# A change to a kernel

A Trainium2 kernel in raw Bass. Each change is traced through the code before it is run; then its result is given, and at the end why.

## The inputs

From the reference program:

~~~python
kernel_name = 'mk_macaron_d1_jaxref_r8_44e826'
~~~

The reference program's inputs, by name, type and shape:

~~~text
L0_attn_x: float32 [1, 2048, 128]
L0_attn_Wq: float32 [128, 128]
L0_attn_bq: float32 [128]
L0_attn_Wk: float32 [128, 128]
L0_attn_bk: float32 [128]
L0_attn_Wv: float32 [128, 128]
L0_attn_bv: float32 [128]
L0_attn_Wo: float32 [128, 128]
L0_attn_bo: float32 [128]
L0_ffn_ln1_w: float32 [128]
L0_ffn_ln2_w: float32 [128]
L0_ffn_wq: float32 [128, 128]
L0_ffn_wk: float32 [128, 64]
L0_ffn_wv: float32 [128, 64]
L0_ffn_wo: float32 [128, 128]
L0_ffn_router_w: float32 [128, 8]
L0_ffn_w_gate: float32 [8, 128, 448]
L0_ffn_w_up: float32 [8, 128, 448]
L0_ffn_w_down: float32 [8, 448, 128]
~~~

## The kernel

This version passes the check below. Parts that the changes do not touch are left out, as marked.

~~~python
import numpy as np
import concourse.bass as bass
from concourse import mybir
F32 = mybir.dt.float32
BF16 = mybir.dt.bfloat16
I32 = mybir.dt.int32
ALU = mybir.AluOpType
ACT = mybir.ActivationFunctionType
AX = mybir.AxisListType
T, D = 2048, 128
TT = T // 128
H, HD = 16, 8
HPG = 4
NG = H // HPG
# ... lines 15 to 22 stand in the diff
SCALE = float(1.0 / np.sqrt(np.float32(HD)))
MASKED = -1e30
ONES = float(np.array([0x3F803F80], np.uint32).view(np.float32)[0])
LN_EPS, RMS_EPS = 1e-5, 1e-6
W_Q, W_QR, W_K, W_KR, W_V = range(5)
V_LN1, V_BV, V_BO, V_LN2 = range(4)
# ... lines 29 to 35 stand in the diff
XR, OR = 8, 4
def core_schedule():
    chunks = []
    for g in range(NG):
        chunks += [(g, c) for c in range(NC)]
    todo = []
# ... lines 42 to 50 stand in the diff
    hop = 215.0
    pe = dve = act = 0.0
    banks = [0.0] * MB
    turn = done = 0
    split_due, late, ready = [], [], {}
    operands = [0.0, 0.0] + [float("inf")] * (NG - 2)
    def run_late(bank):
        nonlocal pe, dve
        kind, j, at = late.pop(0)
        pe = max(pe, at, banks[bank]) + (900 if kind == "project" else 450)
        dve = max(dve, pe + hop) + {"normalise": 500, "turn": 650, "project": 2600}[kind]
        banks[bank] = dve + hop - (2000 if kind == "project" else 0)
        events.append((kind, j))
        c = j if kind != "normalise" else chunks[j][1]
        if kind == "normalise" and chunks[j][0] == NG - 1:
            late.insert(0, ("turn", c, dve + hop))
        elif kind == "turn":
            late.insert(0, ("project", c, dve + hop))
    def fill(until, now, limit=0.0):
        nonlocal pe, dve, turn, done
        forced = until is not None
        bank = turn % MB
        limit = max(limit, pe)
        if split_due and (max(split_due[0][1], banks[bank]) <= limit or
# ... lines 75 to 96 stand in the diff
            if final:
                dve += 180
                split_due.append((j, dve + hop))
        turn += 1
        return True
    def main(start, length, now):
        nonlocal pe
        while fill(None, now, start) and pe < start:
            pass
# ... lines 106 to 111 stand in the diff
            g, c = chunks[j]
# ... lines 113 to 124 stand in the diff
                    operands[g + 1] = pe + 25000
        if s:
# ... lines 127 to 138 stand in the diff
        turn += 1
    return chunks, events, pe
def macaron_kernel(nc, x_in, w5, b4, vecs, wo_w, rope, router, w_gate, w_up, w_down, out):
    def sb(name, shape, dt=F32):
        return nc.alloc_sbuf_tensor(name, shape, dt)
# ... lines 144 to 151 stand in the diff
    onat = sb("onat", [128, TT, D])
    arena = sb("arena", [128, 11 * CH])
    hn = onat
    def tmp(n):
        return arena[:, n * CH:(n + 1) * CH]
    otf = sb("otf", [128, 2, CH])
    rec = sb("rec", [128, 2, CH])
    w5s = otf[:, :, :].rearrange("p a t -> p (a t)")[:, 0:5 * D].rearrange("p (w d) -> p w d", w=5)
# ... lines 160 to 166 left out
    pay = arena[:, 0:TOPK * TT * ROW].rearrange("p (k t c) -> p k t c", k=TOPK, c=ROW)
    xr0 = TOPK * TT * ROW
    xring = arena[:, xr0:xr0 + XR * ROW].rearrange("p (b c) -> p b c", b=XR)
# ... lines 170 to 177 left out
    before = sb("before", [128, E, E])
    inti = sb("inti", [128, NSLOT + TT], I32)
    rw = sb("rw", [128, NSLOT * E])
    cnt = sb("cnt", [128, 4, E])
    posf = sb("posf", [128, TOPK, TT])
    posi = sb("posi", [128, TOPK, TT], I32)
# ... lines 184 to 191 stand in the diff
    mv = sb("mv", [128, TT, 2])
    rst = sb("rst", [128, 4, TT])
# ... lines 194 to 200 stand in the diff
    ps = nc.alloc_psum_tensor("ps", [128, 8, CH], F32)
    pflat = probs[:, :, :, :].rearrange("p a h t -> p (a h t)")
    sgb = [pflat[:, i * CH:i * CH + M] for i in (0, 1)]
    acb = [pflat[:, i * CH:i * CH + M] for i in (2, 3)]
    atb = [pflat[0:MR, i * CH:(i + 1) * CH].rearrange("p (c t) -> p c t", c=MC) for i in (4, 5)]
    qsplit = nc.dram_tensor("qsplit", [3, 128, T], BF16, kind="Internal").ap()
    ksplit = nc.dram_tensor("ksplit", [5, 128, T], BF16, kind="Internal").ap()
    guard = nc.dram_tensor("guard", [MD, 3, 16, 128], BF16, kind="Internal").ap()
    sent = nc.dram_tensor("sent", [NSLOT * 128, ROW], F32, kind="Internal").ap()
    results = nc.dram_tensor("results", [TOPK * T, D], F32, kind="Internal").ap()
    weights_loaded = nc.alloc_semaphore("weights_loaded")
    sems = []
    def sem(name):
        s = nc.alloc_semaphore(name)
        sems.append(s)
        return s
    x_loaded = sem("x_loaded")
    const_ready = sem("const_ready")
    dve_s = sem("dve_s")
    pool_s = sem("pool_s")
# ... lines 221 to 230 left out
    part1_ready = sem("part1_ready")
    part2_ready = sem("part2_ready")
    values_projected = sem("values_projected")
# ... lines 234 to 240 stand in the diff
    scores_ready = sem("scores_ready")
    probs_ready = sem("probs_ready")
    masked = sem("masked")
    values_weighted = sem("values_weighted")
    filler_ready = sem("filler_ready")
    filler_used = sem("filler_used")
    maxima_ready = sem("maxima_ready")
    guard_split = sem("guard_split")
    guard_ready = [sem(f"guard_ready{k}") for k in range(MD)]
    guard_stored = [sem(f"guard_stored{k}") for k in range(MD)]
    output_copied = sem("output_copied")
# ... lines 252 to 278 left out
    results_loaded = [sem(f"results_loaded{c}") for c in range(NC)]
# ... lines 280 to 283 left out
    chunks, events, _ = core_schedule()
    def group_end(g):
        return HPG * sum(TPC * (c + 1) for gg, c in chunks if gg <= g)
    pbuf = [arena[:, 8 * CH:11 * CH][:, k * 3 * CH // 2:(k + 1) * 3 * CH // 2] for k in (0, 1)]
    pbuf.append(rec[:, :, :].rearrange("p a t -> p (a t)")[:, 0:3 * CH // 2])
    def parts(i):
        return pbuf[i % PB].bitcast(BF16).rearrange("p (l t) -> p l t", l=3)
    def stored(i):
        return sum(32 if k % 2 else 16 for k in range(i % PB, i + 1, PB))
# ... lines 293 to 308 stand in the diff
            sp.dma_start(xs[:, :, :], x_in.rearrange("(t p) d -> p t d", p=128)).then_inc(x_loaded, 16)
# ... lines 310 to 320 stand in the diff
            pool.iota(inti[:, NSLOT:], pattern=[[128, TT]], base=0, channel_multiplier=0).then_inc(pool_s, 1)
            pool.iota(rowid[:, :, :], pattern=[[T, TOPK], [128, TT]], base=0, channel_multiplier=1).then_inc(pool_s, 1)
            pool.memset(padrow[:, :], 0.0).then_inc(pool_s, 1)
            pool.memset(below[:, :], 0.0).then_inc(pool_s, 1)
            pool.memset(ones[:, :], 1.0).then_inc(pool_s, 1)
            pool.memset(before[:, :, :], 0.0).then_inc(pool_s, 1)
            pool.wait_ge(pool_s, n + 8)
            pool.iota(padrow[:, D + 1:D + 2].bitcast(I32), pattern=[[0, 1]], base=TOPK * T,
                      channel_multiplier=1).then_inc(const_ready, 1)
            pool.affine_select(out=below[:, :], in_=below[:, :], compare_op=ALU.is_ge, fill=1.0,
                               base=0, pattern=[[-1, 128]], channel_multiplier=1).then_inc(const_ready, 1)
            pool.affine_select(out=before[:, :, :], in_=before[:, :, :], compare_op=ALU.is_ge, fill=1.0,
# ... lines 333 to 349 stand in the diff
        with nc.Block() as block:
            @block.sync
            def _(sp):
# ... lines 353 to 357 left out
                sp.dma_start(wos[:, :], wo_w[one].rearrange("o p d -> (o p) d")).then_inc(params_loaded, 16)
                sp.dma_start(rtab, rope[one].rearrange("o p a t -> (o p) a t")).then_inc(params_loaded, 16)
                def load_first(c):
# ... lines 361 to 367 stand in the diff
                    sp.dma_start(qsplit[:, :, cols].rearrange("l p t -> p l t"), parts(2 * c)).then_inc(parts_stored[2 * c % PB], 16)
                    sp.wait_ge(part2_ready, 2 * c + 2)
                    sp.dma_start(ksplit[0:3, :, cols].rearrange("l p t -> p l t"),
                                 parts(2 * c + 1)).then_inc(parts_stored[(2 * c + 1) % PB], 16)
                    sp.dma_start(ksplit[3:5, :, cols].rearrange("l p t -> p l t"),
# ... lines 373 to 375 left out
                load_first(NC - 1)
                load_operands(sp, 1, slice(0, T), group_loaded[1])
# ... lines 378 to 380 left out
                for ev in events:
                    if ev[0] == "maxout":
                        j = ev[1]
# ... lines 384 to 394 stand in the diff
                                sp.dma_start(dst, src).then_inc(weights_loaded, 16)
                        elif j == BULK + len(bulk):
                            sp.dma_start(sent.rearrange("(j p) c -> p j c", p=128),
# ... lines 398 to 404 stand in the diff
            def _(dve):
                n = [0]
                def link(ins):
                    n[0] += 1
                    ins.then_inc(dve_s, 1)
                    dve.wait_ge(dve_s, n[0])
# ... lines 411 to 419 left out
                for t in range(TT):
                    ins = dve.tensor_scalar(x1[:, t, :], xs[:, t, :], mv[:, t, 0:1], rst[:, 0, t:t + 1],
                                            ALU.subtract, ALU.mult)
# ... lines 423 to 430 left out
                with dve.If(layer == 1):
                    dve.memset(rst[:, 3, :], 1.0).then_inc(dve_s, 1)
                with dve.If(layer != 1):
                    dve.tensor_copy(rst[:, 3, :], rst[:, 1, :]).then_inc(dve_s, 1)
                n[0] += 1
                dve.wait_ge(dve_s, n[0])
                dve.wait_ge(params_loaded, 80)
                def norms(c):
                    for t in range(TPC * c, TPC * (c + 1)):
                        ins = dve.tensor_scalar(x1[:, t, :], xs[:, t, :], mv[:, t, 0:1], rst[:, 0, t:t + 1],
                                                ALU.subtract, ALU.mult)
# ... lines 442 to 447 left out
                def remainder(i):
                    dve.wait_ge(part0_ready, i + 1)
                    dve.tensor_tensor(tmp(6 + i % 2), tmp(4 + i % 2), parts(i)[:, 0, :], ALU.subtract).then_inc(remainder_ready, 1)
                for c in range(NC):
                    cols = slice(c * CH, (c + 1) * CH)
                    for which in (0, 1):
# ... lines 454 to 456 left out
                        for k in (0, 1):
                            dve.wait_ge(projected, 2 * i + k + 1)
                            dve.scalar_tensor_tensor(tmp(2 * (i % 2) + k), ps[:, 2 + 2 * which + k, :],
                                                     b4s[:, 2 * which + k:2 * which + k + 1], rtab[:, k, cols],
# ... lines 461 to 465 left out
                    if c + 2 < NC:
                        norms(c + 2)
                    dve.wait_ge(values_projected, c + 1)
                    dve.tensor_tensor(vv[:, TPC * c:TPC * (c + 1), :, 0:HD],
                                      ps[:, 6 + c % 2, :].rearrange("p (t h d) -> p t h d", t=TPC, h=H),
                                      vbc[:, V_BV:V_BV + 1, :].rearrange("p o (h d) -> p o h d", h=H).broadcast_to(
                                          [128, TPC, H, HD]), ALU.add).then_inc(values_ready, 1)
                dve.wait_ge(part2_ready, 2 * NC - 2)
# ... lines 474 to 480 stand in the diff
                    n[0] += 1
                    ins.then_inc(dve_core_s, 1)
                    dve.wait_ge(dve_core_s, n[0])
# ... lines 484 to 498 stand in the diff
                            if j >= MD:
                                dve.wait_ge(guard_split, j - MD + 1)
                            dve.tensor_reduce(mx[:, j % MD, :], mpart[:, j % MD, :, :, 0:c + 1].rearrange("p h q c -> p (h q) c"), axis=AX.X,
                                              op=ALU.max, negate=True).then_inc(maxima_ready, 1)
# ... lines 503 to 516 stand in the diff
                        turned = ps[:, bank, :].rearrange("p (q h r) -> p q h r", q=TPC, r=32)
                        link(dve.reciprocal(rden[:, :, :, :], turned[:, :, :, HD:HD + 1]))
                        dve.tensor_tensor(
                            onat[:, TPC * c:TPC * (c + 1), 32 * g:32 * g + 32].rearrange("p q (h i) -> p q h i", i=HD),
                            turned[:, :, :, 0:HD], rden[:, :, :, :].broadcast_to([128, TPC, HPG, HD]),
                            ALU.mult).then_inc(filler_used, 1)
                        dve.wait_ge(filler_used, mi)
                        dve.engine_nop().then_inc(output_normalised, 1)
                    elif kind == "turn":
                        c = ev[1]
                        dve.tensor_copy(hT[:, c * CH:(c + 1) * CH], ps[:, bank, :]).then_inc(filler_used, 1)
                    elif kind == "project":
                        c = ev[1]
                        rows = slice(TPC * c, TPC * (c + 1))
                        y = rec[:, 0, :].rearrange("p (t d) -> p t d", d=D)
                        dve.tensor_tensor(y, ps[:, bank, :].rearrange("p (t d) -> p t d", d=D),
                                          vbc[:, V_BO:V_BO + 1, :].broadcast_to([128, TPC, D]),
                                          ALU.add).then_inc(filler_used, 1)
                        dve.wait_ge(filler_used, mi)
                        with dve.If(layer == 1):
                            dve.tensor_tensor(xs[:, rows, :], xs[:, rows, :], y, ALU.add).then_inc(residual_added, 1)
                        with dve.If(layer != 1):
                            dve.tensor_tensor(x1[:, rows, :], x1[:, rows, :], y, ALU.add).then_inc(residual_added, 1)
                        dve.wait_ge(residual_added, c + 1)
                        for k in range(TPC):
                            t = TPC * c + k
                            ins = dve.tensor_tensor_reduce(rec[:, 1, k * D:(k + 1) * D], x1[:, t, :], x1[:, t, :],
                                                           1.0, 0.0, ALU.mult, ALU.add, rst[:, 2, t:t + 1])
# ... lines 545 to 553 stand in the diff
                                       ALU.subtract).then_inc(part2_ready, 1)
                for i in range(2 * NC):
                    pool.wait_ge(terms_ready, 2 * i + 2)
# ... lines 557 to 561 left out
                        third(i - 1)
                third(2 * NC - 1)
# ... lines 564 to 581 stand in the diff
                act.activation(rst[:, 0, :], rst[:, 0, :], ACT.Sqrt).then_inc(roots_ready, 1)
                act.wait_ge(variance_ready, 2)
                act.activation(rst[:, 1, :], rst[:, 1, :], ACT.Sqrt).then_inc(roots_ready, 1)
                def second(i):
                    act.wait_ge(remainder_ready, i + 1)
                    act.activation(parts(i)[:, 1, :], tmp(6 + i % 2), ACT.Copy).then_inc(part1_ready, 1)
                def turned(c):
                    act.wait_ge(tokens_turned, c + 1)
                    act.activation(hT[:, c * CH:(c + 1) * CH], ps[:, c % 2, :], ACT.Copy).then_inc(tokens_copied, 1)
                turned(0)
                for c in range(NC):
                    if c + 1 < NC:
                        turned(c + 1)
                    for i in (2 * c, 2 * c + 1):
# ... lines 596 to 598 left out
                        act.activation(parts(i)[:, 0, :], tmp(4 + i % 2), ACT.Copy).then_inc(part0_ready, 1)
                        if i:
                            second(i - 1)
# ... lines 602 to 622 stand in the diff
                    for k in range(TPC):
                        t = TPC * c + k
# ... lines 625 to 627 left out
                        ins = pe.transpose(ps[:, c % 2, k * 128:(k + 1) * 128], hn[:, t, :], identf[:, :])
                    ins.then_inc(tokens_turned, 1)
                turn_tokens(0)
                for c in range(NC):
                    if c + 1 < NC:
# ... lines 633 to 635 left out
                    for w in range(4):
                        if c:
                            pe.wait_ge(terms_ready, 4 * (c - 1) + w + 1)
                        pe.matmul(ps[:, 2 + w, :], w5s[:, w, :], hT[:, c * CH:(c + 1) * CH],
# ... lines 640 to 642 left out
                    for k in range(TPC):
                        t = TPC * c + k
                        ins = pe.matmul(ps[:, 6 + c % 2, k * 128:(k + 1) * 128], hT[:, t * 128:(t + 1) * 128],
                                        w5s[:, W_V, :], start=True, stop=True)
                    ins.then_inc(values_projected, 1)
                pe.wait_ge(terms_ready, 4 * NC)
                pe.wait_ge(values_ready, NC)
                mi = 0
                pe.wait_ge(output_zeroed, 1)
# ... lines 652 to 677 stand in the diff
                        pe.wait_ge(maxima_ready, j + 1)
                        pe.transpose(ps[0:16, bank, 0:128], mx[:, j % MD, :], identf[:, :]).then_inc(filler_ready, 1)
                    elif kind == "normalise":
                        j = ev[1]
                        pe.wait_ge(output_copied, j + 1)
                        for k in range(TPC):
                            ins = pe.transpose(ps[:, bank, k * 128:(k + 1) * 128],
                                               otf[:, j % 2, k * 128:(k + 1) * 128], identf[:, :])
                        ins.then_inc(filler_ready, 1)
                        written = mi
                    elif kind == "turn":
                        c = ev[1]
                        pe.wait_ge(filler_used, written)
                        for k in range(TPC):
                            ins = pe.transpose(ps[:, bank, k * 128:(k + 1) * 128], onat[:, TPC * c + k, :], identf[:, :])
                        ins.then_inc(filler_ready, 1)
                        written = mi
                    elif kind == "project":
                        c = ev[1]
                        pe.wait_ge(filler_used, written)
                        for k in range(TPC):
                            t = TPC * c + k
                            ins = pe.matmul(ps[:, bank, k * 128:(k + 1) * 128], hT[:, t * 128:(t + 1) * 128],
# ... lines 701 to 720 stand in the diff
                        q0 = max(0, kt - TPC * c) * 128
# ... lines 722 to 731 stand in the diff
        with nc.Block() as block:
            @block.tensor
            def _(pe):
                with pe.If(layer != 1):
                    for c in range(NC):
                        if c >= 2:
                            pe.wait_ge(h2_copied, c - 1)
                        for k in range(TPC):
                            t = TPC * c + k
                            pe.wait_ge(h2_ready, t + 1)
                            ins = pe.transpose(ps[:, 4 + c % 2, k * 128:(k + 1) * 128], pay[:, 0, t, 0:D], identf[:, :])
                        ins.then_inc(h2_turned, 1)
                    pe.wait_ge(weights_loaded, 64)
                    for t in range(TT):
                        pe.wait_ge(h2_copied, t // TPC + 1)
                        ins = pe.matmul(ps[:, 6, t * E:(t + 1) * E], hT[:, t * 128:(t + 1) * 128], rts[:, :],
# ... lines 748 to 751 left out
                    pe.matmul(ps[:, 7, 0:TT * E], below[:, :], taken, start=True, stop=True)
                    pe.matmul(ps[:, 7, TT * E:2 * TT * E], ones[:, :], taken, start=True, stop=True).then_inc(ranks_ready, 1)
            @block.scalar
            def _(act):
                with act.If(layer != 1):
                    act.wait_ge(squares_ready, 1)
                    act.activation(rst[:, 2, :], rst[:, 2, :], ACT.Sqrt).then_inc(root_ready, 1)
                    for c in range(NC):
                        act.wait_ge(h2_turned, c + 1)
                        act.activation(hT[:, c * CH:(c + 1) * CH], ps[:, 4 + c % 2, :], ACT.Copy).then_inc(h2_copied, 1)
                    act.wait_ge(logits_shifted, 1)
                    act.activation(gw[:, 0, :, :], gw[:, 0, :, :], ACT.Exp).then_inc(logits_exp, 1)
            @block.vector
            def _(dve):
                with dve.If(layer != 1):
                    n = [0]
                    def link(ins):
                        n[0] += 1
                        ins.then_inc(dve_router_s, 1)
                        dve.wait_ge(dve_router_s, n[0])
# ... lines 772 to 778 left out
                    lg = ps[:, 6, 0:TT * E].rearrange("p (t e) -> p t e", e=E)
                    shape = [128, TT, E]
                    def wide(k):
                        return gs[:, k, :].rearrange("p (t o) -> p t o", o=1).broadcast_to(shape)
                    revb = rev[:, :].rearrange("p (o e) -> p o e", o=1).broadcast_to(shape)
                    link(dve.tensor_reduce(gs[:, 0, :], lg, axis=AX.X, op=ALU.max))
                    dve.tensor_tensor(gw[:, 0, :, :], lg, wide(0), ALU.subtract).then_inc(logits_shifted, 1)
# ... lines 786 to 789 left out
                    def pick(src, dst, peak, at):
                        link(dve.tensor_reduce(gs[:, peak, :], src, axis=AX.X, op=ALU.max))
                        link(dve.tensor_tensor(gw[:, 7, :, :], src, wide(peak), ALU.is_equal))
                        link(dve.tensor_tensor(gw[:, 7, :, :], gw[:, 7, :, :], revb, ALU.mult))
                        link(dve.tensor_reduce(gs[:, at, :], gw[:, 7, :, :], axis=AX.X, op=ALU.max))
                        link(dve.tensor_tensor(dst, revb, wide(at), ALU.is_equal))
# ... lines 796 to 805 left out
                    link(dve.tensor_copy(tot, ps[:, 7, TT * E:2 * TT * E].rearrange("p (t e) -> p t e", e=E)))
                    a, b = tot, 3
                    step = 1
                    while step < TT:
                        dst = gw[:, b, :, :]
                        dve.tensor_copy(dst[:, 0:step, :], a[:, 0:step, :])
                        link(dve.tensor_tensor(dst[:, step:TT, :], a[:, step:TT, :], a[:, 0:TT - step, :], ALU.add))
                        a, b = dst, 10 - b
                        step *= 2
# ... lines 815 to 840 left out
            def _(pool):
# ... lines 842 to 846 left out
        with nc.Block() as block:
            @block.gpsimd
            def _(pool):
# ... lines 850 to 866 left out
            def _(sp):
                with sp.If(layer != 1):
# ... lines 869 to 876 left out
                    for c in range(NC):
                        for k in range(TOPK):
                            rows = slice(k * T + c * CH, k * T + (c + 1) * CH)
# ... lines 880 to 883 left out
            def _(pe):
                def turn(u):
# ... lines 886 to 888 left out
                    pe.transpose(ps[:, 7, 0:128], xring[:, u % XR, 0:D], identf[:, :]).then_inc(tile_turned, 1)
# ... lines 890 to 925 left out
            def _(act):
                def copy_turned(u):
# ... lines 928 to 930 left out
                    act.activation(xt[:, u % 2, :], ps[:, 7, 0:128], ACT.Copy).then_inc(tile_copied, 1)
                with act.If(layer != 1):
                    copy_turned(0)
                    for i in range(NSLOT + 1):
                        if i + 1 < NSLOT:
                            copy_turned(i + 1)
                        if i < NSLOT:
# ... lines 938 to 940 left out
                            act.activation(sgb[i % 2], ps[:, 2 * (i % 2), 0:M], ACT.Silu).then_inc(silu_ready, 1)
                        if i:
# ... lines 943 to 946 left out
                            act.activation(atb[u % 2], ps[0:MR, 4 + u % 2, :].rearrange("p (c t) -> p c t", c=MC),
                                           ACT.Copy).then_inc(act_copied, 1)
            @block.vector
            def _(dve):
                with dve.If(layer != 1):
                    for i in range(NSLOT + 2):
                        if i < NSLOT:
# ... lines 954 to 958 left out
                            dve.scalar_tensor_tensor(acb[i % 2], sgb[i % 2], xring[:, i % XR, D:D + 1],
                                                     ps[:, 2 * (i % 2) + 1, 0:M], ALU.mult, ALU.mult).then_inc(act_ready, 1)
                        if i >= 2:
# ... lines 962 to 965 left out
                            dve.tensor_copy(obuf[:, u % OR, :], ps[:, 6, 0:D]).then_inc(out_copied, 1)
# ... lines 967 to 978 left out
    with nc.Block() as block:
        @block.sync
        def _(sp):
# ... lines 982 to 996 left out
def kernel(**inputs):
# ... lines 998 to 1004 left out
    def heads(w):
# ... lines 1006 to 1039 left out
~~~

## The check

Each version is built for the chip and then run in the instruction-level simulator with its race detector on. The run must end, and the outputs must be finite and agree with the reference within bounds. A version can fail by a data race, a semaphore race, a deadlock, NaN or inf, wrong values, a read of memory that it has not written, or a refusal by the build. The simulator fills memory that was never written with NaN and refuses most reads of bytes that still belong to an earlier tile.

## Change 1, to the kernel above

~~~diff
--- before.py
+++ after.py
@@ -15,8 +15,9 @@
 CH = 512
 NC = T // CH
 TPC = CH // 128
-KROWS = 96
-GUARD = 9 * HD
+NP = HPG // 2
+HALF = 64
+GUARD = HD
 E, M = 8, 448
 MC, MR = 4, 112
 NLAYER = 3
@@ -29,7 +30,8 @@
 TOPK = 2
 NSLOT = (TOPK * T + E * 127) // 128
 ROW = D + 2
-SB, MB = 3, 3
+SB, MB = 3, 2
+ACC = SB + 2 * MB
 BULK = 2 * NC
 PB = 3
 MD = 4
@@ -42,9 +44,9 @@
     for j, (g, c) in enumerate(chunks):
         units = []
         for qt in range(TPC):
-            units += [(j, qt, h, 1, kc) for h in range(HPG) for kc in range(c)]
-            some = min(HPG, TPC // (qt + 1))
-            units += [(j, qt, h, some, c) for h in range(0, HPG, some)]
+            units += [(j, qt, p, 1, kc) for p in range(NP) for kc in range(c)]
+            some = min(NP, TPC // (qt + 1))
+            units += [(j, qt, p, some, c) for p in range(0, NP, some)]
         todo += [("rowmax",) + u + (k == len(units) - 1,) for k, u in enumerate(units)]
     steps = [(j, kt) for j, (g, c) in enumerate(chunks) for kt in range(TPC * (c + 1))]
     events = []
@@ -75,22 +77,22 @@
                           forced and (done == len(todo) or todo[done][1] > until)):
             j, at = split_due.pop(0)
             pe = max(pe, banks[bank], at) + 220
-            dve = max(dve, pe + hop) + 1000
-            banks[bank] = dve - 400 + hop
-            ready[j] = dve + 5500
+            dve = max(dve, pe + hop) + 300
+            banks[bank] = dve + hop
+            ready[j] = dve + 7500
             events.append(("maxout", j))
         elif late and max(late[0][2], banks[bank]) <= limit:
             run_late(bank)
         else:
             if done == len(todo):
                 return False
-            _, j, qt, h, some, kc, final = todo[done]
+            _, j, qt, p, some, kc, final = todo[done]
             g, c = chunks[j]
             if not forced and (banks[bank] > limit or j > now + MD - 1 or operands[g] > limit):
                 return False
             width = min(CH, (TPC * c + qt + 1) * 128 - kc * CH) * some
-            pe = max(pe, banks[bank], operands[g]) + width / 2.4 + 3 + (56 * some if kc == c else 0)
-            dve = max(dve, pe + hop) + 65 + width * 1.04
+            pe = max(pe, banks[bank], operands[g]) + width / 2.4 + 6 + (112 * some if kc == c else 0)
+            dve = max(dve, pe + hop) + 65 + 2 * width * 1.04
             banks[bank] = dve + hop
             events.append(todo[done])
             done += 1
@@ -106,6 +108,7 @@
         pe = max(pe, start) + length
     exp_at = {}
     values_at = {}
+    acc_free = 0.0
     for s in range(len(steps) + 1):
         j, kt = steps[s] if s < len(steps) else (len(chunks), 0)
         if s < len(steps):
@@ -113,12 +116,13 @@
             while j not in ready:
                 fill(j, j)
             n = CH - max(0, kt - TPC * c) * 128
-            for h in range(HPG):
-                u = HPG * s + h
-                main(max(exp_at.get(u - SB, 0.0) + hop, ready[j]), n / 2.4 + 3, j)
-                act = max(act, pe + hop, values_at.get(s - 2, 0.0) + hop) + 52 + n * 0.83
-                exp_at[u] = act
-                events.append(("scores", s, j, kt, h))
+            for p in range(NP):
+                u = HPG * s + 2 * p
+                main(max(exp_at.get(u + 1 - SB, 0.0) + hop, ready[j]), 2 * n / 2.4 + 6, j)
+                for k in (0, 1):
+                    act = max(act, pe + hop, values_at.get(s - 2, 0.0) + hop) + 52 + n * 0.83
+                    exp_at[u + k] = act
+                events.append(("scores", s, j, kt, p))
             if s and g and (c, kt) == (1, 0):
                 events.append(("reload", g - 1))
                 if g + 1 < NG:
@@ -127,12 +131,13 @@
             pj, pk = steps[s - 1]
             n = CH - max(0, pk - TPC * chunks[pj][1]) * 128
             masking = 900 if pk >= TPC * chunks[pj][1] else 0
-            main(exp_at[HPG * s - 1] + hop + masking, 4 * n / 2.4 + 60, min(j, len(chunks) - 1))
+            main(max(exp_at[HPG * s - 1] + hop + masking, acc_free), 4 * n / 2.4 + 200, min(j, len(chunks) - 1))
             values_at[s - 1] = pe
             events.append(("values", s - 1, pj, pk))
             if pj != j:
                 events.append(("evacuate", pj))
                 act = max(act, pe + hop) + 480
+                acc_free = act + hop
                 late.append(("normalise", pj, act + hop))
     while late:
         run_late(turn % MB)
@@ -144,8 +149,10 @@
     xs = sb("xs", [128, TT, D])
     x1 = sb("x1", [128, TT, D])
     hT = sb("hT", [128, T])
-    qa = sb("qa", [128, 2, HPG, T], BF16)
-    ka = sb("ka", [128, 2, HPG, T], BF16)
+    qa = sb("qa", [128, 2, NP, T], BF16)
+    ka = sb("ka", [128, 2, NP, T], BF16)
+    qx = sb("qx", [128, 2, NP, T], BF16)
+    kx = sb("kx", [128, 2, NP, T], BF16)
     vv = sb("vv", [128, TT, H, HD + 1])
     probs = sb("probs", [128, 2, HPG, CH])
     rtab = probs[:, :, :, :].rearrange("p a h t -> p a (h t)")
@@ -184,8 +191,8 @@
     etf = sb("etf", [128, NSLOT])
     eti = sb("eti", [128, NSLOT], I32)
     identf = sb("identf", [128, 128])
-    identb = sb("identb", [128, 128], BF16)
-    mask_rows = sb("mask_rows", [128, 128], BF16)
+    identb = sb("identb", [128, 2, 128], BF16)
+    mask_rows = sb("mask_rows", [128, 2, 128], BF16)
     revi = sb("revi", [128, E], mybir.dt.int32)
     rev = sb("rev", [128, E])
     stats = sb("stats", [128, TT, 6])
@@ -194,7 +201,8 @@
     mpart = sb("mpart", [128, MD, HPG, TPC, NC])
     mx = sb("mx", [128, MD, 16])
     m3 = arena[0:16, CH:CH + MD * 3 * 64].bitcast(BF16).rearrange("p (j l t) -> p j l t", j=MD, l=3)
-    mr = arena[0:16, 0:128]
+    mraw = arena[0:16, 0:MD * 128].rearrange("p (j t) -> p j t", j=MD)
+    mr = arena[0:16, 3 * CH:3 * CH + 128]
     rden = sb("rden", [128, TPC, HPG, 1])
     gw = rec[:, :, :].rearrange("p a (b t e) -> p (a b) t e", t=TT, e=E)
     gs = sb("gs", [128, 6, TT])
@@ -234,7 +242,8 @@
     values_ready = sem("values_ready")
     parts_stored = [sem(f"parts_stored{k}") for k in range(PB)]
     params_loaded = sem("params_loaded")
-    guard_zeroed = sem("guard_zeroed")
+    maxima_copied = sem("maxima_copied")
+    maxima_parts = sem("maxima_parts")
     output_zeroed = sem("output_zeroed")
     chunk_loaded = [sem(f"chunk_loaded{c}") for c in range(NC)]
     group_loaded = [sem(f"group_loaded{g}") for g in range(NG)]
@@ -293,16 +302,20 @@
     def masks_to(j, kt):
         return TPC * j + kt - TPC * chunks[j][1] + 1
     def load_operands(sp, g, cols, done):
-        b, heads, rows = g % 2, slice(g * HPG, (g + 1) * HPG), 3 * HD
-        for r in range(3):
-            for src, at, dst in ((qsplit, 0, qa), (ksplit, r * HD, ka)):
-                sp.dma_start(dst[r * rows:(r + 1) * rows, b, :, cols],
-                             src.rearrange("l (i h) t -> (l i) h t", h=H)[at:at + rows, heads, cols]
-                             ).then_inc(done, 16)
-    def guard_rows(b):
-        return qa[64:96, b, :, :].rearrange("p h t -> p (h t)").bitcast(F32)
-    def key_guard(b):
-        return ka[64:96, b, :, :].rearrange("p h t -> p (h t)").bitcast(F32)
+        b, rows = g % 2, 3 * HD
+        qs = qsplit.rearrange("l (i g p o) t -> (l i) g o p t", g=NG, o=2, p=NP)[:, g]
+        ks = ksplit.rearrange("l (i g p o) t -> (l i) g o p t", g=NG, o=2, p=NP)[:, g]
+        for o in (0, 1):
+            at = HALF * o
+            for r, n in ((0, rows), (1, rows), (2, HALF - 2 * rows)):
+                first = (r + 1) % 3 * HD
+                sp.dma_start(qa[at + r * rows:at + r * rows + n, b, :, cols], qs[0:n, o, :, cols]).then_inc(done, 16)
+                sp.dma_start(ka[at + r * rows:at + r * rows + n, b, :, cols],
+                             ks[first:first + n, o, :, cols]).then_inc(done, 16)
+            sp.dma_start(qx[at:at + HD, b, :, cols], qs[2 * HD:3 * HD, o, :, cols]).then_inc(done, 16)
+            sp.dma_start(kx[at:at + HD, b, :, cols], ks[2 * HD:3 * HD, o, :, cols]).then_inc(done, 16)
+    def words(t):
+        return t[:, :, :, :].rearrange("p b h t -> p (b h t)").bitcast(F32)
     with nc.Block() as block:
         @block.sync
         def _(sp):
@@ -310,11 +323,11 @@
             sp.wait_ge(x_loaded, 16)
         @block.gpsimd
         def _(pool):
-            pool.memset(key_guard(1), ONES).then_inc(pool_s, 1)
+            pool.memset(words(qx), 0.0).then_inc(pool_s, 1)
             pool.wait_ge(pool_s, 1)
             n = 1
-            for tile, value in ((identf, 0.0), (identb, 0.0), (mask_rows, 0.0)):
-                pool.memset(tile[:, :], value).then_inc(pool_s, 1)
+            for tile, value in ((identf[:, :], 0.0), (identb[:, :, :], 0.0), (mask_rows[:, :, :], 0.0)):
+                pool.memset(tile, value).then_inc(pool_s, 1)
                 n += 1
             pool.iota(revi[:, :], pattern=[[-1, E]], base=E, channel_multiplier=0).then_inc(pool_s, 1)
             pool.iota(inti[:, 0:NSLOT], pattern=[[1, NSLOT]], base=0, channel_multiplier=0).then_inc(pool_s, 1)
@@ -333,17 +346,26 @@
                                base=0, pattern=[[-1, E], [1, E]], channel_multiplier=0).then_inc(const_ready, 1)
             pool.tensor_copy(jstep[:, :], inti[:, 0:NSLOT]).then_inc(const_ready, 1)
             pool.tensor_copy(kstep[:, :], inti[:, NSLOT:]).then_inc(const_ready, 1)
-            for tile in (identf, identb):
-                pool.affine_select(out=tile[:, :], in_=tile[:, :], compare_op=ALU.not_equal, fill=1.0,
-                                   base=0, pattern=[[-1, 128]], channel_multiplier=1).then_inc(const_ready, 1)
-            pool.affine_select(out=mask_rows[:, :], in_=mask_rows[:, :], compare_op=ALU.is_ge, fill=MASKED,
+            pool.affine_select(out=identf[:, :], in_=identf[:, :], compare_op=ALU.not_equal, fill=1.0,
                                base=0, pattern=[[-1, 128]], channel_multiplier=1).then_inc(const_ready, 1)
+            def select(t, op, fill, base, step, channel):
+                pool.affine_select(out=t, in_=t, compare_op=op, fill=fill, base=base, pattern=[[step, t.shape[-1]]],
+                                   channel_multiplier=channel).then_inc(const_ready, 1)
+            select(identb[:, 0, :], ALU.not_equal, 1.0, 0, -1, 1)
+            select(identb[:, 1, HALF:128], ALU.not_equal, 1.0, 0, -1, 1)
+            select(identb[:, 1, 0:HALF], ALU.not_equal, 1.0, -HALF, -1, 1)
+            select(mask_rows[:, 0, :], ALU.is_ge, MASKED, 0, -1, 1)
+            select(mask_rows[:, 1, HALF:128], ALU.is_ge, MASKED, 0, -1, 1)
+            select(mask_rows[:, 1, 0:HALF], ALU.is_ge, MASKED, -HALF, -1, 1)
+            pool.wait_ge(const_ready, 12)
+            select(mask_rows[:, 1, HALF:128], ALU.is_ge, MASKED, HALF - 1, 0, -1)
+            select(mask_rows[:, 1, 0:HALF], ALU.is_ge, 0.0, -HALF, 0, 1)
             pool.tensor_copy(rev[:, :], revi[:, :]).then_inc(const_ready, 1)
-            pool.wait_ge(const_ready, 9)
+            pool.wait_ge(const_ready, 15)
         @block.vector
         def _(dve):
             dve.memset(vv[:, :, :, :], 1.0).then_inc(dve_s, 1)
-            dve.memset(key_guard(0), ONES).then_inc(dve_s, 1)
+            dve.memset(words(kx), ONES).then_inc(dve_s, 1)
             dve.wait_ge(dve_s, 2)
     nc.all_engine_barrier(sems_to_clear=all_sems)
     with nc.Fori(0, NLAYER) as layer:
@@ -361,7 +383,6 @@
                     for i in (2 * c, 2 * c + 1):
                         sp.wait_ge(parts_stored[i % PB], stored(i))
                     load_operands(sp, 0, slice(c * CH, (c + 1) * CH), chunk_loaded[c])
-                sp.wait_ge(guard_zeroed, 2)
                 for c in range(NC):
                     cols = slice(c * CH, (c + 1) * CH)
                     sp.wait_ge(part2_ready, 2 * c + 1)
@@ -384,11 +405,14 @@
                         g, c = chunks[j]
                         sp.wait_ge(guard_split, j + 1)
                         if j >= MD:
-                            sp.wait_ge(guard_ready[j % MD], 16 * (j // MD))
+                            sp.wait_ge(guard_ready[j % MD], 32 * (j // MD))
                         sp.dma_start(guard[j % MD].rearrange("l r t -> r l t"), m3[:, j % MD, :, :]).then_inc(guard_stored[j % MD], 16)
                         sp.wait_ge(guard_stored[j % MD], 16 * (j // MD + 1))
-                        sp.dma_start(qa[GUARD:GUARD + 3, g % 2, :, c * CH:(c + 1) * CH],
-                                     guard[j % MD].rearrange("l (h q) t -> l h (q t)", h=HPG)).then_inc(guard_ready[j % MD], 16)
+                        for o in (0, 1):
+                            at = HALF * o + GUARD
+                            sp.dma_start(qx[at:at + 3, g % 2, :, c * CH:(c + 1) * CH],
+                                         guard[j % MD].rearrange("l (p o q) t -> l o p (q t)", p=NP, o=2)[:, o]
+                                         ).then_inc(guard_ready[j % MD], 16)
                         if BULK <= j < BULK + len(bulk):
                             dst, src = bulk[j - BULK]
                             with sp.If(layer == 0):
@@ -398,7 +422,7 @@
                                          padrow[:, :].rearrange("p (o c) -> p o c", o=1).broadcast_to([128, NSLOT, ROW])
                                          ).then_inc(sent_reset, 16)
                     elif ev[0] == "reload" and ev[1] + 2 < NG:
-                        sp.wait_ge(guard_zeroed, ev[1] + 3)
+                        sp.wait_ge(scores_ready, group_end(ev[1]))
                         load_operands(sp, ev[1] + 2, slice(0, T), group_loaded[ev[1] + 2])
                 sp.wait_ge(sent_reset, 16)
             @block.vector
@@ -474,7 +498,7 @@
                 remainder(2 * NC - 1)
                 dve.wait_ge(rotated, 2 * NC)
                 dve.wait_ge(values_ready, NC)
-                dve.memset(ps[:, 6:8, :], 0.0).then_inc(output_zeroed, 1)
+                dve.memset(ps[:, ACC, :], 0.0).then_inc(output_zeroed, 1)
                 mi = 0
                 n = [0]
                 def link(ins):
@@ -484,15 +508,15 @@
                 for ev in events:
                     kind = ev[0]
                     if kind in ("rowmax", "maxout", "normalise", "turn", "project"):
-                        bank = SB + mi % MB
+                        bank = SB + 2 * (mi % MB)
                         mi += 1
                         dve.wait_ge(filler_ready, mi)
                     if kind == "rowmax":
-                        _, j, qt, h0, some, kc, final = ev
+                        _, j, qt, p, some, kc, final = ev
                         g, c = chunks[j]
                         w = min(CH, (TPC * c + qt + 1) * 128 - kc * CH)
-                        dve.tensor_reduce(mpart[:, j % MD, h0:h0 + some, qt, kc],
-                                          ps[:, bank, 0:some * w].rearrange("p (h w) -> p h w", h=some),
+                        dve.tensor_reduce(mpart[:, j % MD, 2 * p:2 * (p + some), qt, kc].rearrange("p (k o) -> p o k", o=2),
+                                          ps[:, bank:bank + 2, 0:some * w].rearrange("p o (k w) -> p o k w", k=some),
                                           axis=AX.X, op=ALU.max).then_inc(filler_used, 1)
                         if final:
                             dve.wait_ge(filler_used, mi)
@@ -503,14 +527,10 @@
                     elif kind == "maxout":
                         j = ev[1]
                         if j >= MD:
-                            dve.wait_ge(guard_ready[j % MD], 16 * (j // MD))
-                        src = ps[0:16, bank, 0:128]
-                        link(dve.tensor_copy(m3[:, j % MD, 0, :], src))
-                        dve.tensor_tensor(mr, src, m3[:, j % MD, 0, :], ALU.subtract).then_inc(filler_used, 1)
+                            dve.wait_ge(guard_split, j - MD + 1)
+                        dve.tensor_copy(mraw[:, j % MD, :], ps[0:16, bank, 0:128]).then_inc(filler_used, 1)
                         dve.wait_ge(filler_used, mi)
-                        link(dve.tensor_copy(m3[:, j % MD, 1, :], mr))
-                        dve.tensor_tensor(m3[:, j % MD, 2, :], mr, m3[:, j % MD, 1, :],
-                                          ALU.subtract).then_inc(guard_split, 1)
+                        dve.engine_nop().then_inc(maxima_copied, 1)
                     elif kind == "normalise":
                         j = ev[1]
                         g, c = chunks[j]
@@ -545,9 +565,6 @@
                         link(ins)
             @block.gpsimd
             def _(pool):
-                for b in (0, 1):
-                    pool.memset(guard_rows(b), 0.0).then_inc(guard_zeroed, 1)
-                pool.wait_ge(guard_zeroed, 2)
                 def third(i):
                     pool.wait_ge(part1_ready, i + 1)
                     pool.tensor_tensor(parts(i)[:, 2, :], tmp(6 + i % 2), parts(i)[:, 1, :],
@@ -564,18 +581,28 @@
                 pool.wait_ge(part2_ready, 2 * NC)
                 for ev in events:
                     if ev[0] == "scores":
-                        _, s, j, kt, h = ev
-                        if kt >= TPC * chunks[j][1] and h == HPG - 1:
+                        _, s, j, kt, p = ev
+                        if kt >= TPC * chunks[j][1] and p == NP - 1:
                             pool.wait_ge(probs_ready, HPG * (s + 1))
                             own = probs[:, s % 2, :, 0:128]
                             pool.affine_select(out=own, in_=own, compare_op=ALU.is_ge, fill=0.0, base=0,
                                                pattern=[[0, HPG], [1, 128]], channel_multiplier=-1
                                                ).then_inc(masked, 1)
-                    elif ev[0] == "reload" and ev[1] + 2 < NG:
-                        pool.wait_ge(scores_ready, group_end(ev[1]))
-                        pool.wait_ge(masked, TPC * NC * (ev[1] + 1) + TPC)
-                        pool.memset(guard_rows(ev[1] % 2), 0.0).then_inc(guard_zeroed, 1)
-                        pool.wait_ge(guard_zeroed, ev[1] + 3)
+                    elif ev[0] == "maxout":
+                        j = ev[1]
+                        pool.wait_ge(maxima_copied, j + 1)
+                        if j >= MD:
+                            pool.wait_ge(guard_stored[j % MD], 16 * (j // MD))
+                        raw = mraw[:, j % MD, :]
+                        pool.tensor_copy(m3[:, j % MD, 0, :], raw).then_inc(maxima_parts, 1)
+                        pool.wait_ge(maxima_parts, 3 * j + 1)
+                        pool.tensor_tensor(mr, raw, m3[:, j % MD, 0, :], ALU.subtract).then_inc(maxima_parts, 1)
+                        pool.wait_ge(maxima_parts, 3 * j + 2)
+                        pool.tensor_copy(m3[:, j % MD, 1, :], mr).then_inc(maxima_parts, 1)
+                        pool.wait_ge(maxima_parts, 3 * j + 3)
+                        pool.tensor_tensor(m3[:, j % MD, 2, :], mr, m3[:, j % MD, 1, :],
+                                           ALU.subtract).then_inc(guard_split, 1)
+                        pool.wait_ge(guard_split, j + 1)
             @block.scalar
             def _(act):
                 act.wait_ge(variance_ready, 1)
@@ -602,21 +629,22 @@
                 second(2 * NC - 1)
                 for ev in events:
                     if ev[0] == "scores":
-                        _, s, j, kt, h = ev
+                        _, s, j, kt, p = ev
                         g, c = chunks[j]
                         n = CH - max(0, kt - TPC * c) * 128
-                        u = HPG * s + h
-                        if s >= 2 and h == 0:
+                        if s >= 2 and p == 0:
                             act.wait_ge(values_weighted, s - 1)
-                        act.wait_ge(scores_ready, u + 1)
-                        act.activation(probs[:, s % 2, h, 0:n], ps[:, u % SB, 0:n], ACT.Exp,
-                                       scale=SCALE).then_inc(probs_ready, 1)
+                        for h in (2 * p, 2 * p + 1):
+                            u = HPG * s + h
+                            act.wait_ge(scores_ready, u + 1)
+                            act.activation(probs[:, s % 2, h, 0:n], ps[:, u % SB, 0:n], ACT.Exp,
+                                           scale=SCALE).then_inc(probs_ready, 1)
                     elif ev[0] == "evacuate":
                         j = ev[1]
                         act.wait_ge(values_weighted, sum(TPC * (c + 1) for _, c in chunks[:j + 1]))
                         if j >= 2:
                             act.wait_ge(output_normalised, j - 1)
-                        act.activation(otf[:, j % 2, :], ps[:, 6 + j % 2, :], ACT.Copy).then_inc(output_copied, 1)
+                        act.activation(otf[:, j % 2, :], ps[:, ACC, :], ACT.Copy).then_inc(output_copied, 1)
             @block.tensor
             def _(pe):
                 def turn_tokens(c):
@@ -652,26 +680,34 @@
                 for ev in events:
                     kind = ev[0]
                     if kind in ("rowmax", "maxout", "normalise", "turn", "project"):
-                        bank = SB + mi % MB
+                        bank = SB + 2 * (mi % MB)
                         if mi >= MB:
                             pe.wait_ge(filler_used, mi - MB + 1)
                         mi += 1
                     if kind == "rowmax":
-                        _, j, qt, h0, some, kc, final = ev
+                        _, j, qt, p0, some, kc, final = ev
                         g, c = chunks[j]
                         b = g % 2
-                        if qt == 0 and h0 == 0 and (kc == 0 or c == 0):
-                            pe.wait_ge(group_loaded[g] if g else chunk_loaded[c], 16 * 6)
+                        if qt == 0 and p0 == 0 and (kc == 0 or c == 0):
+                            pe.wait_ge(group_loaded[g] if g else chunk_loaded[c], 16 * 16)
                         tile = TPC * c + qt
                         n = min(CH, (tile + 1) * 128 - kc * CH)
                         diag = kc == c
                         for k in range(some):
-                            dst = ps[:, bank, k * n:(k + 1) * n]
-                            ins = pe.matmul(dst, qa[0:KROWS, b, h0 + k, tile * 128:(tile + 1) * 128],
-                                            ka[0:KROWS, b, h0 + k, kc * CH:kc * CH + n], start=True, stop=not diag)
-                            if diag:
-                                ins = pe.matmul(dst[:, n - 128:n], identb[:, :], mask_rows[:, :],
-                                                start=False, stop=True)
+                            for o in (0, 1):
+                                rows = slice(HALF * o, HALF * (o + 1))
+                                ins = pe.matmul(ps[:, bank + o, k * n:(k + 1) * n],
+                                                qa[rows, b, p0 + k, tile * 128:(tile + 1) * 128],
+                                                ka[rows, b, p0 + k, kc * CH:kc * CH + n],
+                                                start=k == 0, stop=not diag)
+                        if diag:
+                            for k in range(some):
+                                for half in (0, 1):
+                                    for o in (0, 1):
+                                        rows = slice(HALF * o, HALF * (o + 1))
+                                        ins = pe.matmul(ps[:, bank + o, (k + 1) * n - 128:(k + 1) * n],
+                                                        identb[rows, half, :], mask_rows[rows, half, :],
+                                                        start=False, stop=half == 1 and k == some - 1)
                         ins.then_inc(filler_ready, 1)
                     elif kind == "maxout":
                         j = ev[1]
@@ -701,20 +737,26 @@
                                             wos[:, :], start=True, stop=True)
                         ins.then_inc(filler_ready, 1)
                     elif kind == "scores":
-                        _, s, j, kt, h = ev
+                        _, s, j, kt, p = ev
                         g, c = chunks[j]
                         b = g % 2
-                        if kt == 0 and h == 0:
-                            pe.wait_ge(guard_ready[j % MD], 16 * (j // MD + 1))
+                        if kt == 0 and p == 0:
+                            pe.wait_ge(guard_ready[j % MD], 32 * (j // MD + 1))
                         q0 = max(0, kt - TPC * c) * 128
                         n = CH - q0
-                        u = HPG * s + h
-                        if u >= SB:
-                            pe.wait_ge(probs_ready, u - SB + 1)
-                        dst = ps[:, u % SB, 0:n]
-                        pe.matmul(dst, ka[0:KROWS, b, h, kt * 128:(kt + 1) * 128],
-                                  qa[0:KROWS, b, h, c * CH + q0:(c + 1) * CH],
-                                  start=True, stop=True).then_inc(scores_ready, 1)
+                        u = HPG * s + 2 * p
+                        if u + 1 >= SB:
+                            pe.wait_ge(probs_ready, u + 1 - SB + 1)
+                        keys = slice(kt * 128, (kt + 1) * 128)
+                        queries = slice(c * CH + q0, (c + 1) * CH)
+                        for o in (0, 1):
+                            rows = slice(HALF * o, HALF * (o + 1))
+                            pe.matmul(ps[:, (u + o) % SB, 0:n], ka[rows, b, p, keys], qa[rows, b, p, queries],
+                                      start=True, stop=False)
+                        for o in (0, 1):
+                            rows = slice(HALF * o, HALF * (o + 1))
+                            pe.matmul(ps[:, (u + o) % SB, 0:n], kx[rows, b, p, keys], qx[rows, b, p, queries],
+                                      start=False, stop=True).then_inc(scores_ready, 1)
                     elif kind == "values":
                         _, s, j, kt = ev
                         g, c = chunks[j]
@@ -722,10 +764,10 @@
                         pe.wait_ge(probs_ready, HPG * (s + 1))
                         if kt >= TPC * c:
                             pe.wait_ge(masked, masks_to(j, kt))
-                        if kt == 0 and j >= 2:
-                            pe.wait_ge(output_copied, j - 1)
+                        if kt == 0 and j >= 1:
+                            pe.wait_ge(output_copied, j)
                         for h in range(HPG):
-                            ins = pe.matmul(ps[32 * h:32 * h + HD + 1, 6 + j % 2, q0:CH],
+                            ins = pe.matmul(ps[32 * h:32 * h + HD + 1, ACC, q0:CH],
                                             vv[:, kt, g * HPG + h, :], probs[:, s % 2, h, 0:CH - q0],
                                             start=kt == 0, stop=kt == TPC * (c + 1) - 1)
                         ins.then_inc(values_weighted, 1)
~~~

### Trace

1. Hunks in order.
 - Constants: `NP`, `HALF` = 64, `GUARD` = 8, `MB` = 2, `ACC` = 3+4 = 7.
 - Scheduler: units become head pairs; cost numbers and `acc_free` change.
 - Tiles: `qa`/`ka` shrink to NP; `qx`, `kx`, `mraw` are added; `identb`/`mask_rows` gain a half axis; `mr` moves.
 - Semaphores: `guard_zeroed` goes; `maxima_copied` and `maxima_parts` come.
 - `load_operands`: 16 DMAs instead of 6.
 - Setup: new memsets and `affine_select`s; const_ready reaches 15.
 - SP: two guard DMAs per chunk; `reload` waits on scores_ready.
 - DVE: two-bank row maximum; maxout becomes a copy.
 - Pool: the three-way split moves here.
 - ACT: pairs, and one accumulator bank.
 - PE: 64-row tiles and a single ACC bank.

2. Operand rows. `(i g p o)` has i = 128/16 = 8 and head = 4g+2p+o, the old numbering. q levels 0,1,2 meet k levels 1,2,0 for r=0 (`first`=8) and 2,0,1 for r=1 (`first`=16). For r=2, n=16 and `first`=0, so q levels 0,1 meet k levels 0,1. That is eight products in 24+24+16 = 64 rows, so every row of a half is written. The ninth, level 2 by level 2, goes to rows 0..7 of `qx`/`kx`. All nine are present, each once.

3. Are the other `qx`/`kx` rows initialised? `pool.memset(words(qx), 0.0)` and `dve.memset(words(kx), ONES)` cover both buffers before the barrier. The DMAs then write 0..7, and the guard writes `qx` rows 8..10 of each half. Rows 11..63 give 0·1. Guard rows left from an earlier group or layer are replaced per chunk before scores, and rowmax no longer reads them, so removing the zeroing is sound. Rowmax lacks only the smallest product, which barely moves a softmax shift; numerator and denominator share that shift.

4. DMA counts. Per `o` there are 3·2+2 = 8, times two is 16; `16 * 16` agrees. Guard: two DMAs give 32 per chunk; `32 * (j // MD + 1)` and SP's `32 * (j // MD)` agree for j=0, 4 and 15. Each wait asks for a full total, so engine-wise partial increments of two DMAs cannot satisfy it early.

5. Mask construction. The const_ready count before `wait_ge(const_ready, 12)` is padrow, below, before, jstep, kstep (5), identf (6), three identb (9), three mask (12). Two more selects and rev make 15. The earlier `n + 8` still has n=4.
 Values: `identb[:,1,64:]` is one at m=p+64 for p<64; `identb[:,1,0:64]` at m=p-64 for p≥64.
 `mask_rows[:,1,64:]` holds the triangle for p<64. The later select with 63-p fills MASKED for p≥64, whose query is p-64 and whose key is at least 64: right.
 `mask_rows[:,1,0:64]` is the triangle for p≥64. For p<64 it was all MASKED, and the select with p-64 resets it to 0: right, since query p+64 exceeds the key.
 Each 64-row half therefore yields the full 128×128 mask over its two `half` matmuls.

6. Rowmax PSUM bits. Diagonal, qt=0: some=2, n=128; qt=1: some=2, n=256, giving 512 columns; qt=2,3: some=1. Could `start=k == 0` leave k=1 accumulating on old data? The Trainium skill (PSUM page) says the first-matmul flag clears the written-bits of the whole 2 KiB bank in the quadrants written, so k=1 finds clear bits and overwrites. The masks then add. No second start disturbs k=0.

7. Row tiles in one bank. The PSUM page warns that two row tiles writing the same bank together collide. Rowmax keeps o=0 in `bank` and o=1 in `bank + 1`, masks included: banks 3,4 or 5,6. Scores use `(u + o) % SB`: u=0 gives banks 0,1; u=2 gives 2,0; u=4 gives 1,2. Bank 0 passes from tile 0 to tile 1 at u=2, where the wait is `probs_ready` ≥ 2+1-3+1 = 1, so ACT has read unit 0. At u=4 the wait is 3, covering units 1 and 2. The later full-height fillers wait `filler_used` mi-MB+1, the previous user of that pair.

8. DVE reduce. The input is `[128,2,some,w]` across two banks. The output is `2 * p:2 * (p + some)` viewed as o,k, so head 2(p+k)+o receives its own maximum. `mx` is ordered (h q), and the guard is read back as (p o q): the same order. The guard DMA shape is [3,2,512] on both sides.

9. Pool split. GpSimd reads `mraw`, which is SBUF, so its lack of a PSUM port is respected. DVE writes `mraw[:, j % MD, :]` after `guard_split` j-MD+1, by which time Pool has read the slot. `engine_nop` follows the `filler_used` wait before `maxima_copied`. Pool waits j+1, then `guard_stored` for the old m3 slot, and `maxima_parts` 3j+1..3j+3 link the steps; for j=15 these are 46..48. `mr` is reused only after `guard_split` j+1.
 Arena columns: mraw 0..511, m3 512..1279, mr 1536..1663; disjoint. Earlier tmp users there end before `rotated` 2·NC on DVE, and before Pool's `part2_ready` 2·NC.

10. Reload. SP waits `scores_ready` ≥ group_end. All rowmax and score reads of that group precede on PE, whose matmuls complete in program order by the skill's TensorE page. Earlier loads and guard writes were awaited by PE before those scores, so overwriting `qx`/`kx` is ordered as well. The guard write for a later group follows rowmax, which follows `group_loaded`.

11. Accumulator. Bank 7 is zeroed after `values_ready`, and PE waits `output_zeroed`. Bank 6 as a filler is free after PE's own `values_ready` NC wait. Chunk j, kt=0 waits `output_copied` j, so chunk j-1 was copied before the restart. kt=0 has q0=0, so the flag clears and covers all columns.

12. Deadlock. Every engine walks one event list. Evacuate j-1 is appended before any values of j. Pool's mask for s follows ACT's exponentials of s, which need values s-2, earlier in the list. Pool's maxout needs only DVE's maxout of the same event and older stores. Scores j come after maxout j through `while j not in ready`.
 Could evacuate j wait for a normalise j-2 placed too late? At least twelve steps, about 36 `main` calls, lie between, and `fill` takes late work ahead of rowmax. In the last group the chain of turn and project costs about 5 µs, and the chunk that follows c=0 is eight steps long. The order holds, although it rests on the scheduler's estimates.

13. Space. `qa`+`ka` were 64 KiB; the four tiles are 4·16 KiB = 64 KiB. `identb` and `mask_rows` add 512 bytes together.

14. Nothing found is a fault. The riskiest new access is the pair of row tiles rotating over three score banks, closed by `pe.wait_ge(probs_ready, u + 1 - SB + 1)`. The residual doubt is the emitted order around the single accumulator. The forecast is that the version passes.

Verdict before the run: it passes the check (chance of passing: 83 in 100).

### Result

The version passed the check. It also gave the right result on a Trainium2 chip.

## Why change 1 passed

A near version produced NaN or inf:

~~~text
NonfiniteError: dt.float32@ps_set:[[4096, 128], [1, 512]]_acted has 6784 nonfinite elements, 10.3515625%
~~~

From that version to this one:

~~~diff
--- before.py
+++ after.py
@@ -203,5 +203,5 @@
     m3 = arena[0:16, CH:CH + MD * 3 * 64].bitcast(BF16).rearrange("p (j l t) -> p j l t", j=MD, l=3)
     mraw = arena[0:16, 0:MD * 128].rearrange("p (j t) -> p j t", j=MD)
-    mr = arena[0:16, 2 * CH:2 * CH + 128]
+    mr = arena[0:16, 3 * CH:3 * CH + 128]
     rden = sb("rden", [128, TPC, HPG, 1])
     gw = rec[:, :, :].rearrange("p a (b t e) -> p (a b) t e", t=TT, e=E)
~~~

The easiest place to break is the placement of the Pool's scratch inside `arena`. The rule comes from the code: buffers cut from one tile must not overlap while live.

`m3` takes columns 512 to 1279 (512 + 4·3·64 words) and `mraw` takes 0 to 511. The line that keeps it right is `mr = arena[0:16, 3 * CH:3 * CH + 128]`, columns 1536 to 1663.

The near version put `mr` at 1024 to 1151, on the same 16 partitions. Its first half is slot 2, level 2 of `m3` (1024 to 1087); its second half is slot 3, level 0 (1088 to 1151). When j % 4 is 3, `pool.tensor_tensor(mr, raw, m3[:, j % MD, 0, :], ALU.subtract)` overwrites the level it is reading. fp32 residuals are then stored and read back as bf16 guard values.

A guard value belongs to one query and multiplies a row of ones over the keys, so a bad one spoils all 128 keys of its column. The message counts 6784 = 53·128 of 128·512 elements, which fits 53 whole query columns. Likely, huge positive guards make `Exp` overflow; the message names `ps`, but neither the arena buffer nor the chunk.

The trace in hindsight. The forecast was right. Step 9 decided it: it added up `mraw` 0 to 511, `m3` 512 to 1279 and `mr` 1536 to 1663 and found them disjoint, the very property the near version lacked. It also closed slot reuse through `guard_split` and `guard_stored`.



Step 2 rested on a left-out line for what `ksplit[3:5]` receives, and step 9 partly so for the earlier `tmp` users. Step 12 rested on the scheduler's estimates. The run settles these for this schedule: no deadlock, race or wrong value appeared. The chip run also gave the right result. Step 14 named the score banks as riskiest; no run of a near version tests that ranking.

To carry over. When a change moves scratch buffers inside a shared arena, compute each view's column range in words, counting bf16 packing and all slots, and check that views live together are disjoint. An overlap can spare some slots and corrupt only others.
